# A change to a kernel

A Trainium2 kernel in raw Bass for eight cores. Each change is traced through the code before it is run; then its result is given, and at the end why.

## The inputs

From the reference program:

~~~python
kernel_name = 'mk_recurrent_d2_jaxref_1024_9b3c95'
~~~

The reference program's inputs, by name, type and shape, before any split over the cores:

~~~text
L0_attn_x: float32 [8, 4096, 1024]
L0_attn_Wk: float32 [1024, 1024]
L0_attn_Wv: float32 [1024, 1024]
L0_attn_Wr: float32 [1024, 1024]
L0_attn_Wo: float32 [1024, 1024]
L0_attn_time_decay: float32 [1024]
L0_attn_time_first: float32 [1024]
L0_ffn_w_gate: int32 [3072, 1024]
L0_ffn_w_up: int32 [3072, 1024]
L0_ffn_w_down: int32 [1024, 3072]
L1_attn_guidance_trajectories: float32 [512, 1024]
L1_ffn_weight: float32 [1024, 1024]
~~~

## The kernel

This version passes the check below. Parts that the changes do not touch are left out, as marked.

~~~python
import contextlib
import numpy as np
import ml_dtypes
import concourse.bass as bass
import concourse.mybir as mybir
from concourse.bass_utils import run_bass_kernel_spmd
F32 = mybir.dt.float32
BF16 = mybir.dt.bfloat16
I32 = mybir.dt.int32
AF = mybir.ActivationFunctionType
ALU = mybir.AluOpType
AX = mybir.AxisListType.X
S, D, HID, G = 4096, 1024, 3072, 512
T = 512
NT = T // 128
NCH = S // T
DB = D // 128
HB = HID // 128
GB = G // 128
NU = 28
NR = 4
XO = 8
KVR_BANKS = (6, 7, 0, 1, 2, 3)
def _r(t, pat, **kw):
    return t.rearrange(pat, **kw)
def window_weights():
    W = 8
    def pw(s, k):
        if s - W + k < 0 or s < 1:
            return 0.0
        w = min(s, W)
        j = k - (W - w)
        return 0.1 + 0.9 * j / (w - 1) if w > 1 else 0.1
    mcat = np.zeros((128, 256), np.float64)
    mfirst = np.zeros((128, 128), np.float64)
    for s in range(128):
        for k in range(W):
            j = s - W + 1 + k
            if j >= 0:
                mcat[j, s] = pw(128 + s, k)
                mfirst[j, s] = pw(s, k)
            else:
                mcat[128 + j, 128 + s] = pw(128 + s, k)
    return mcat.astype(np.float32), mfirst.astype(np.float32)
def build_fused():
    nc = bass.Bass("TRN2", target_bir_lowering=False)
    def dram(name, shape, dt, kind="ExternalInput"):
        return nc.dram_tensor(name, shape, dt, kind=kind).ap()
    x_in = dram("x", [S, D], F32)
    w_kvr = dram("w_kvr", [8, 128, 3072], F32)
    w_gu = dram("w_gu", [12, 128, 4096], I32)
    w_o = dram("w_o", [2, 128, 4096], F32)
    w_d = dram("w_d", [6, 128, 4096], I32)
    td_c = dram("td_c", [128, DB], F32)
    tf_c = dram("tf_c", [128, DB], F32)
    guid_d = dram("guid", [G, D], F32)
    wlT_d = dram("wlT", [D, D], F32)
    ident_d = dram("ident", [128, 128], BF16)
    mcat_d = dram("mcat", [128, 256], F32)
    mfirst_d = dram("mfirst", [128, 128], F32)
    ones_d = dram("ones", [128, 128], F32)
    out_d = dram("out", [S, D], F32, "ExternalOutput")
    b_kvr = dram("b_kvr", [8, 128, 3072], BF16, "Internal")
    b_gu = dram("b_gu", [12, 128, 4096], BF16, "Internal")
    b_o = dram("b_o", [2, 128, 4096], BF16, "Internal")
    b_d = dram("b_d", [6, 128, 4096], BF16, "Internal")
    es = contextlib.ExitStack()
    sbt = lambda name, shape, dt: es.enter_context(nc.sbuf_tensor(name, shape, dt))
    ring = [sbt("ring%d" % i, [128, 4096], BF16) for i in range(NR)]
    xbuf = [sbt("xa", [128, NT, D], F32), sbt("xb", [128, NT, D], F32)]
    xn0T = sbt("xn0T", [128, DB, T], BF16)
    kc = [sbt("kc%d" % i, [128, T], BF16) for i in range(2)]
    kvs = sbt("kvs", [128, 8, T], BF16)
    trs = sbt("trs", [128, DB, T], BF16)
    zs = [sbt("zs%d" % i, [128, T], F32) for i in range(2)]
    wkv = [sbt("wkv%d" % i, [128, T], BF16) for i in range(2)]
    h_sb = sbt("h", [128, HB, T], BF16)
    sgt = [sbt("sgt%d" % i, [128, T], BF16) for i in range(2)]
    g0 = [sbt("g0_%d" % i, [128, T], BF16) for i in range(2)]
    t1 = [sbt("t1_%d" % i, [128, T], BF16) for i in range(2)]
    xnt = [sbt("xnt%d" % i, [128, D], BF16) for i in range(2)]
    xn1T = sbt("xn1T", [128, DB, XO + T], BF16)
    eT = sbt("eT", [128, DB, T], BF16)
    dif = sbt("dif", [128, 5, D], BF16)
    exps = [sbt("exp%d" % i, [128, G], BF16) for i in range(2)]
    gwT = sbt("gwT", [128, GB, 128], BF16)
# ... lines 87 to 119 left out
    rsum = sbt("rsum", [128, 2], F32)
    gn2 = sbt("gn2", [128, GB], F32)
    ginv = sbt("ginv", [128, GB], F32)
    aw = sbt("aw", [128, DB], F32)
    awsum = sbt("awsum", [128, 1], F32)
    scaleB = sbt("scaleB", [128, 1], F32)
    rscB = sbt("rscB", [128, 1], F32)
    stmp = sbt("stmp", [128, 1], F32)
    ps = es.enter_context(nc.psum_tensor("ps", [128, 8, 512], F32))
    pt = [es_bank for es_bank in (ps[:, 4, :].bitcast(BF16), ps[:, 5, :].bitcast(BF16))]
    names = ["ident", "consts", "wl_in", "gu_in", "xin00", "xin01", "xin02", "xin03", "xin10", "xin11", "xin12", "xin13",
             "cl0", "cl1", "cl2", "cl3", "ld0", "ld1", "ld2", "ld3", "wb0", "wb1", "wb2", "wb3", "st0", "st1",
             "x0_tp", "x1_tp", "e_tp", "k_mm", "v_mm", "r_mm", "gate_mm", "up_mm", "o_mm", "du_mm", "dn_mm",
             "den_mm", "dots_mm", "gw_mm", "num_mm", "f1_mm", "g_tp", "tot_mm",
             "apre", "k_ev", "th_ev", "x0_ev", "x1_ev", "m2_a", "w_a", "sg_a", "exp_a", "g1_a", "s_ev", "g0_a",
             "gsq_a", "abs_a", "gt_ev",
             "dpre", "bs0_d", "bn0_d", "ap0_d", "t1_d", "x1_d", "bs1_d", "bn1_d", "ap1_d", "col_d", "kv_d",
             "e_d", "dif_ev", "den_d", "mc_d", "rs_d", "mg_d", "gw_ev", "tg_d", "h_d", "scan_d", "wkv_d", "out_d",
             "gnrm_d", "asum_d", "scl_d", "wp_d", "wl_d",
             "ppre", "pstep", "r0_p", "r1_p", "mag_p", "st_p", "x2_p", "ginv_p"]
    q = {n: es.enter_context(nc.semaphore(n)) for n in names}
    xin = [[q["xin%d%d" % (b, j)] for j in range(NT)] for b in range(2)]
    cl = [q["cl%d" % i] for i in range(NR)]
    ld = [q["ld%d" % i] for i in range(NR)]
    wb = [q["wb%d" % i] for i in range(NR)]
    st = [q["st0"], q["st1"]]
    def unit_bf(u):
        if u < 8:
            return b_kvr[u], 3072
        if u < 20:
            return b_gu[u - 8], 4096
        if u in (20, 24):
            return b_o[(u - 20) // 4], 4096
        return b_d[u - 21 if u < 24 else u - 22], 4096
    def unit_in(u):
        if u < 8:
            return w_kvr[u]
        if u < 20:
            return w_gu[u - 8]
        if u in (20, 24):
            return w_o[(u - 20) // 4]
        return w_d[u - 21 if u < 24 else u - 22]
    BF_FROM = (2, 3, 3, 4)
    def wait_landed(e, c, u):
        s = u % NR
        if c < BF_FROM[s]:
            e.wait_ge(cl[s], 16 * (7 * c + u // NR + 1))
        else:
            e.wait_ge(ld[s], 16 * (7 * (c - BF_FROM[s]) + u // NR + 1))
    def wait_written_back(e, c, u):
        s = u % NR
        if c == BF_FROM[s] - 1 and u >= NR:
            e.wait_ge(wb[s], 16 * (u // NR))
        elif c == BF_FROM[s] and u < NR:
            e.wait_ge(wb[s], 16 * 7)
    def wait_consumed(e, n):
        c, u = n // NU, n % NU
        if u < 8:
            e.wait_ge(q["r_mm"], 8 * c + u + 1)
        elif u < 20:
            e.wait_ge(q["up_mm"], 24 * c + 2 * (u - 8) + 2)
        elif u == 20 or u == 24:
            e.wait_ge(q["o_mm"], 8 * c + u - 16)
        elif u == 23 or u == 27:
            e.wait_ge(q["dn_mm"], 8 * c + u - 19)
        else:
            e.wait_ge(q["du_mm"], 4 * c + (u - 20 if u < 24 else u - 22))
    def xtile(c, j):
        return xbuf[c % 2][:, j, :]
    xn1_flat = _r(xn1T[:], "p b t -> p (b t)").bitcast(F32)
    eT_flat = _r(eT[:], "p b t -> p (b t)").bitcast(F32)
    dif_flat = _r(dif[:], "p a d -> p (a d)").bitcast(F32)
    guid_st = [tg[0][:], tg[1][:], xn1_flat[:, 0:D], xn1_flat[:, D:2 * D]]
    wl_st = [xbuf[1][:, j, :] for j in range(NT)] + [eT_flat[:, 0:D], eT_flat[:, D:2 * D],
                                                     dif_flat[:, 0:D], dif_flat[:, D:2 * D]]
    def sp(e):
        def load_x(c, j):
            r0 = c * T + j * 128
            e.dma_start(out=xtile(c, j), in_=x_in[r0:r0 + 128, :]).then_inc(xin[c % 2][j], 16)
        def store(t):
            e.wait_ge(q["x2_p"], t + 1)
            e.dma_start(out=out_d[t * 128:(t + 1) * 128, :], in_=tg[t % 2][:]).then_inc(st[t % 2], 16)
        def write_back(c, u):
            if 0 <= c and c == BF_FROM[u % NR] - 1:
                dst, cols = unit_bf(u)
                wait_landed(e, c, u)
                e.dma_start(out=dst, in_=ring[u % NR][:, 0:cols]).then_inc(wb[u % NR], 16)
# ... lines 207 to 236 left out
    def pool(e):
        steps = [0]
        def fence(ins):
            ins.then_inc(q["pstep"], 1)
            steps[0] += 1
            e.wait_ge(q["pstep"], steps[0])
        def rsqrt(dst, v, n, done):
            y, a = py_[:, 0:n], pa_[:, 0:n]
            fence(e.tensor_tensor(y, v, mhalf[:, 0:n], ALU.pow))
            fence(e.tensor_tensor(a, y, y, ALU.mult))
            fence(e.tensor_tensor(a, a, v, ALU.mult))
            fence(e.tensor_scalar(a, a, -0.5, 1.5, ALU.mult, ALU.add))
            ins = e.tensor_tensor(dst, y, a, ALU.mult)
            if done is None:
                fence(ins)
            else:
                ins.then_inc(q[done], 1)
        def cast(c, u):
            s = u % NR
            if c >= min(NCH, BF_FROM[s]):
                return
            _, cols = unit_bf(u)
            wait_consumed(e, c * NU + u - NR)
            wait_written_back(e, c, u)
            e.dma_start(out=ring[s][:, 0:cols], in_=unit_in(u)).then_inc(cl[s], 16)
        def first_cast(u):
            e.dma_start(out=ring[u][:, 0:3072], in_=unit_in(u)).then_inc(cl[u], 16)
        def ln0_rstd(c, j):
            e.wait_ge(q["bn0_d"], 4 * c + j + 1)
            fence(e.tensor_scalar(pv_[:, 0:1], mv0[:, j, 1:2], 1e-5, None, ALU.add))
            rsqrt(rstd0[:, j:j + 1], pv_[:, 0:1], 1, "r0_p")
        def ln1_rstd(c, j):
            e.wait_ge(q["bn1_d"], 4 * c + j + 1)
            fence(e.tensor_scalar(pv_[:, 0:1], mv1[:, j, 1:2], 1e-5, None, ALU.add))
            rsqrt(rstd1[:, j:j + 1], pv_[:, 0:1], 1, "r1_p")
        def window_stats(c):
            if c > 0:
                e.wait_ge(q["den_mm"], c)
                e.wait_ge(q["mg_d"], 4 * c)
                e.tensor_copy(w5[:, 0:1], w5[:, NT:NT + 1])
            e.wait_ge(q["m2_a"], 4 * (c + 1))
# ... lines 278 to 287 left out
        def last_add(c, i):
            t = 4 * c + i
            e.wait_ge(q["tg_d"], t + 1)
            e.tensor_tensor(tg[t % 2][:], tg[t % 2][:], xtile(c, i), ALU.add).then_inc(q["x2_p"], 1)
        def guidance_norms():
            e.wait_ge(q["gsq_a"], 4)
            fence(e.tensor_scalar(pv_[:], gn2[:], 1e-16, None, ALU.max))
            rsqrt(ginv[:], pv_[:], GB, "ginv_p")
# ... lines 296 to 299 left out
        for j in range(NT):
            ln0_rstd(0, j)
            if j > 0:
                first_cast(j)
        for c in range(NCH):
            for u in range(NU):
                if c > 0:
# ... lines 307 to 309 left out
                    elif u == 5:
                        window_stats(c - 1)
                    elif u >= 10 and u < 20 and u % 3 == 1:
                        last_add(c - 1, (u - 10) // 3)
                elif u == 10:
                    guidance_norms()
                if u == 20 and c + 1 < NCH:
                    for j in range(NT):
                        ln0_rstd(c + 1, j)
                cast(c + (u + NR) // NU, (u + NR) % NU)
        for j in range(NT):
            ln1_rstd(NCH - 1, j)
        window_stats(NCH - 1)
        for i in range(NT):
            last_add(NCH - 1, i)
    def pe(e):
        def flip(bank, src, done):
            for b in range(DB):
                m = e.transpose(pt[bank][:, b * 128:(b + 1) * 128], src(b), identb[:])
            m.then_inc(q[done], 1)
        def x0_flip(c, j):
            e.wait_ge(q["ap0_d"], 4 * c + j + 1)
            if j >= 2:
                e.wait_ge(q["x0_ev"], 4 * c + j - 1)
            elif c == 1:
                e.wait_ge(q["scl_d"], 3)
                e.wait_ge(q["gt_ev"], 4)
            elif c > 1:
                e.wait_ge(q["gw_ev"], 4 * (c - 2) + j + 3)
            flip(j % 2, lambda b: xnt[j % 2][:, b * 128:(b + 1) * 128], "x0_tp")
        def x1_flip(c, j):
            e.wait_ge(q["ap1_d"], 4 * c + j + 1)
            if j >= 2:
                e.wait_ge(q["x1_ev"], 4 * c + j - 1)
            elif c + 1 < NCH:
                e.wait_ge(q["x0_ev"], 4 * (c + 1) + j + 3)
            else:
                e.wait_ge(q["gw_ev"], 4 * (c - 1) + j + 3)
            flip(j % 2, lambda b: xnt[j % 2][:, b * 128:(b + 1) * 128], "x1_tp")
        def e_flip(c, j):
            e.wait_ge(q["e_d"], 4 * c + j + 1)
            if j >= 2:
                e.wait_ge(q["dif_ev"], 4 * c + j - 1)
            else:
                e.wait_ge(q["x1_ev"], 4 * c + j + 3)
            flip(j % 2, lambda b: eT[:, b, j * 128:(j + 1) * 128], "e_tp")
        def den(c):
            e.wait_ge(q["w_a"], c + 1)
            e.wait_ge(q["dif_ev"], 4 * c + 4)
            o = ps[:, 5, 0:NT]
            if c == 0:
                e.matmul(o[:, 0:1], mfirst[:], w5[:, 1:2], start=True, stop=True)
                e.matmul(o[:, 1:NT], mcat[:, 0:128], w5[:, 2:NT + 1], start=True, stop=False)
                m = e.matmul(o[:, 1:NT], mcat[:, 128:256], w5[:, 1:NT], start=False, stop=True)
            else:
                e.matmul(o, mcat[:, 0:128], w5[:, 1:NT + 1], start=True, stop=False)
                m = e.matmul(o, mcat[:, 128:256], w5[:, 0:NT], start=False, stop=True)
            m.then_inc(q["den_mm"], 1)
        def dots(c, i):
            if i == 0:
                e.wait_ge(q["dif_ev"], 4 * c + 4)
            elif i == 1:
                e.wait_ge(q["den_d"], 2 * c + 1)
            else:
                e.wait_ge(q["gw_ev"], 4 * c + i - 1)
            for b in range(DB):
                m = e.matmul(ps[:, 4 + i % 2, :], eT[:, b, i * 128:(i + 1) * 128], guid_nT[:, b, :],
                             start=(b == 0), stop=(b == DB - 1))
            m.then_inc(q["dots_mm"], 1)
        def f1(c, i, bank):
            t = 4 * c + i
            if bank == 6:
                if i > 0:
                    e.wait_ge(q["tg_d"], t)
                else:
                    e.wait_ge(q["k_ev"], 8 * (c + 1) + 7)
                    e.wait_ge(q["kv_d"], 8 * (c + 1) + 7)
            elif i >= 2:
                e.wait_ge(q["g1_a"], t - 1)
            if c == 0 and i == 0:
                e.wait_ge(q["wl_d"], 8)
            e.wait_ge(q["x1_ev"], t + 1)
            for b in range(DB):
                for h2 in range(2):
                    m = e.matmul(ps[:, bank + h2, :], xn1T[:, b, XO + i * 128:XO + (i + 1) * 128],
                                 wl_tern[:, b, h2 * 512:(h2 + 1) * 512], start=(b == 0), stop=(b == DB - 1))
            m.then_inc(q["f1_mm"], 1)
        def gws(c, i):
            t = 4 * c + i
            e.wait_ge(q["mg_d"], t + 1)
            for gi in range(GB):
                o = ps[:, 4 + i % 2, gi * 128:(gi + 1) * 128]
                m = e.matmul(o, exps[t % 2][:, gi * 128:(gi + 1) * 128], mg[t % 2][:, 0:128],
                             start=True, stop=(t == 0))
                if t > 0:
                    m = e.matmul(o, exps[1 - t % 2][:, gi * 128:(gi + 1) * 128],
                                 mg[1 - t % 2][:, 128:256], start=False, stop=True)
            m.then_inc(q["gw_mm"], 1)
        def num(c, i, own):
            t = 4 * c + i
            if own:
                if i > 0:
                    e.wait_ge(q["tg_d"], t)
                else:
                    e.wait_ge(q["s_ev"], 8 * (c + 1))
            else:
                e.wait_ge(q["g1_a"], t + 1)
            e.wait_ge(q["mc_d"], t + 1)
            for h2 in range(2):
                e.matmul(ps[:, 6 + h2, :], mc[t % 2][:, 0:128], dif[:, t % 5, h2 * 512:(h2 + 1) * 512],
                         start=True, stop=False)
            if t > 0:
                for h2 in range(2):
                    e.matmul(ps[0:32, 6 + h2, :], mc[1 - t % 2][:, 128:160],
                             dif[:, (t - 1) % 5, h2 * 512:(h2 + 1) * 512], start=False, stop=False)
            e.wait_ge(q["gw_ev"], t + 1)
            for gi in range(GB):
                for h2 in range(2):
                    m = e.matmul(ps[:, 6 + h2, :], gwT[:, gi, :], guidb[:, gi, h2 * 512:(h2 + 1) * 512],
                                 start=False, stop=(gi == GB - 1))
            m.then_inc(q["num_mm"], 1)
        def kvr(c):
            if c == NCH:
                for j in range(NT):
                    x1_flip(c - 1, j)
                f1(c - 1, 0, 0)
                for j in range(NT):
                    e_flip(c - 1, j)
                f1(c - 1, 1, 2)
                return
            e.wait_ge(q["x0_ev"], 4 * c + 4)
            for eb in range(DB):
                wait_landed(e, c, eb)
                wv = ring[eb % NR][:, 0:3072].rearrange("p (k i e) -> p k i e", k=3, i=DB)
                for k, done, evicted in ((0, "k_mm", "k_ev"), (1, "v_mm", "kv_d"), (2, "r_mm", "th_ev")):
                    n = 3 * eb + k
                    if n >= 6:
                        e.wait_ge(q[evicted], 8 * c + eb - 1)
                    elif c > 0 and n < 2:
                        e.wait_ge(q["s_ev"], 8 * c - 1 + n)
                    elif c > 0:
                        e.wait_ge(q["g0_a"], 8 * (c - 1) + 4 + n - 1)
                    for i in range(DB):
                        m = e.matmul(ps[:, KVR_BANKS[n % 6], :], wv[:, k, i, :], xn0T[:, i, :],
                                     start=(i == 0), stop=(i == DB - 1))
                    m.then_inc(q[done], 1)
                if c > 0:
                    if eb < 2:
                        x1_flip(c - 1, 2 * eb)
                        x1_flip(c - 1, 2 * eb + 1)
                    elif eb < 4:
                        e_flip(c - 1, 2 * eb - 4)
                        e_flip(c - 1, 2 * eb - 3)
        def ug(c):
            if c == NCH:
                L = c - 1
                den(L)
                dots(L, 0)
                dots(L, 1)
                gws(L, 0)
                num(L, 0, True)
                f1(L, 2, 0)
                dots(L, 2)
                gws(L, 1)
                num(L, 1, True)
# ... lines 475 to 481 left out
            for hb in range(HB):
# ... lines 483 to 485 left out
                wv = ring[u % NR][:].rearrange("p (b k i e) -> p b k i e", b=2, k=2, i=DB)
                for k, done, evicted in ((0, "gate_mm", "sg_a"), (1, "up_mm", "h_d")):
                    if hb >= 2:
                        e.wait_ge(q[evicted], 24 * c + hb - 1)
                    elif hb == 0 and k == 0:
                        e.wait_ge(q["th_ev"], 8 * c + 7)
                    elif hb == 0:
                        e.wait_ge(q["k_ev"], 8 * c + 8)
                    elif k == 0:
                        e.wait_ge(q["kv_d"], 8 * c + 8)
                    else:
                        e.wait_ge(q["th_ev"], 8 * c + 8)
                    for i in range(DB):
# ... lines 499 to 527 left out
        def od(c):
            for h2 in range(2):
                u = 20 + 4 * h2
                wait_landed(e, c, u)
                if h2 == 0:
                    e.wait_ge(q["out_d"], 8 * c + 8)
                wv = ring[u % NR][:].rearrange("p (i e) -> p i e", i=DB)
                for j in range(NT):
# ... lines 536 to 538 left out
                    elif c > 0:
                        e.wait_ge(q["tg_d"], 4 * c)
                    else:
                        e.wait_ge(q["kv_d"], 7)
                        e.wait_ge(q["k_ev"], 7)
                    for i in range(DB):
                        m = e.matmul(ps[:, 6 + j % 2, :], trs[:, i, j * 128:(j + 1) * 128], wv[:, i, :],
                                     start=(i == 0), stop=(i == DB - 1))
                    m.then_inc(q["o_mm"], 1)
                if h2 == 0:
                    e.wait_ge(q["h_d"], 24 * c + 24)
                elif c + 1 < NCH:
                    x0_flip(c + 1, 3)
                for v in range(3):
# ... lines 553 to 555 left out
                    for j in range(NT):
                        if v == 0 and h2 == 1:
                            e.wait_ge(q["g0_a"], 8 * c + j + 1)
                        for b in range(8):
                            m = e.matmul(ps[:, j, :], h_sb[:, 8 * v + b, j * 128:(j + 1) * 128], wv[:, b, :],
                                         start=(v == 0 and b == 0), stop=(v == 2 and b == 7))
                        if v == 2:
                            m.then_inc(q["dn_mm"], 1)
                        elif j == NT - 1:
                            m.then_inc(q["du_mm"], 1)
                    if h2 == 0 and c + 1 < NCH:
                        x0_flip(c + 1, v)
        e.wait_ge(q["ident"], 16)
        for j in range(NT):
            x0_flip(0, j)
        for c in range(NCH + 1):
            kvr(c)
            ug(c)
            if c < NCH:
                od(c)
    def dve(e):
        def ln0_stats(c, j):
            e.wait_ge(xin[c % 2][j], 16 * (c // 2 + 1))
            e.bn_stats(bst0[:, j, 0:6], xtile(c, j)[:, 0:512])
            e.bn_stats(bst0[:, j, 6:12], xtile(c, j)[:, 512:1024]).then_inc(q["bs0_d"], 1)
            e.wait_ge(q["bs0_d"], 4 * c + j + 1)
            e.bn_aggr(mv0[:, j, :], bst0[:, j, :]).then_inc(q["bn0_d"], 1)
        def ln0_apply(c, j):
            if j >= 2:
                e.wait_ge(q["x0_tp"], 4 * c + j - 1)
            elif c == 1:
                e.wait_ge(q["g_tp"], 4)
            elif c > 1:
                e.wait_ge(q["x1_tp"], 4 * (c - 2) + j + 3)
            e.wait_ge(q["r0_p"], 4 * c + j + 1)
            e.tensor_scalar(xnt[j % 2][:], xtile(c, j), mv0[:, j, 0:1], rstd0[:, j:j + 1],
                            ALU.subtract, ALU.mult).then_inc(q["ap0_d"], 1)
        def residual(c, h2, j):
            n = 8 * c + 4 * h2 + j
            half = slice(h2 * 512, (h2 + 1) * 512)
            e.wait_ge(q["g0_a"], n + 1)
            e.wait_ge(q["s_ev"], n + 1)
            e.tensor_tensor(t1[j % 2][:], kvs[:, 4 * h2 + j, :], g0[j % 2][:], ALU.mult).then_inc(q["t1_d"], 1)
            e.wait_ge(q["t1_d"], n + 1)
            e.tensor_tensor(xtile(c, j)[:, half], xtile(c, j)[:, half], t1[j % 2][:], ALU.add
                            ).then_inc(q["x1_d"], 1)
            e.wait_ge(q["x1_d"], n + 1)
            e.bn_stats(bst1[:, j, 6 * h2:6 * h2 + 6], xtile(c, j)[:, half]).then_inc(q["bs1_d"], 1)
            if h2 == 1:
                e.wait_ge(q["bs1_d"], n + 1)
                e.bn_aggr(mv1[:, j, :], bst1[:, j, :]).then_inc(q["bn1_d"], 1)
        def ln1_apply(c, j):
            if j >= 2:
                e.wait_ge(q["x1_tp"], 4 * c + j - 1)
            elif c + 1 < NCH:
                e.wait_ge(q["x0_tp"], 4 * (c + 1) + j + 3)
            e.wait_ge(q["r1_p"], 4 * c + j + 1)
            e.tensor_scalar(xnt[j % 2][:], xtile(c, j), mv1[:, j, 0:1], rstd1[:, j:j + 1],
                            ALU.subtract, ALU.mult).then_inc(q["ap1_d"], 1)
        def diffs(c, j):
            e.wait_ge(q["x1_ev"], 4 * c + j + 1)
            a = XO + j * 128
            e.tensor_tensor(eT[:, :, j * 128:(j + 1) * 128], xn1T[:, :, a:a + 128], xn1T[:, :, a - 1:a + 127],
                            ALU.subtract).then_inc(q["e_d"], 1)
        def dif_evict(c, j):
            t = 4 * c + j
            e.wait_ge(q["e_tp"], t + 1)
            e.tensor_copy(dif[:, t % 5, :], pt[j % 2]).then_inc(q["dif_ev"], 1)
        def kv(c, eb):
            e.wait_ge(q["k_ev"], 8 * c + eb + 1)
            e.wait_ge(q["v_mm"], 8 * c + eb + 1)
            e.tensor_tensor(kvs[:, eb, :], ps[:, KVR_BANKS[(3 * eb + 1) % 6], :], kc[eb % 2][:], ALU.mult
                            ).then_inc(q["kv_d"], 1)
        def recur(c, eb):
            n = 8 * c + eb
            z = zs[eb % 2]
            e.wait_ge(q["kv_d"], n + 1)
            e.tensor_tensor_scan(z[:], dec[:, eb:eb + 1].broadcast_to([128, T]), kvs[:, eb, :],
                                 zcarry[:, eb:eb + 1], ALU.mult, ALU.add).then_inc(q["scan_d"], 1)
            e.wait_ge(q["scan_d"], n + 1)
            e.scalar_tensor_tensor(wkv[eb % 2][:, 0:1], kvs[:, eb, 0:1], eu[:, eb:eb + 1], zcarry[:, eb:eb + 1],
                                   ALU.mult, ALU.add)
            e.scalar_tensor_tensor(wkv[eb % 2][:, 1:T], kvs[:, eb, 1:T], eu[:, eb:eb + 1], z[:, 0:T - 1],
                                   ALU.mult, ALU.add).then_inc(q["wkv_d"], 1)
            e.wait_ge(q["wkv_d"], n + 1)
            e.tensor_copy(zcarry[:, eb:eb + 1], z[:, T - 1:T])
            e.wait_ge(q["th_ev"], n + 1)
            e.scalar_tensor_tensor(trs[:, eb, :], trs[:, eb, :], 1.0, wkv[eb % 2][:], ALU.add, ALU.mult
                                   ).then_inc(q["out_d"], 1)
        def window_matrix(c, i):
            t = 4 * c + i
            e.wait_ge(q["st_p"], c + 1)
            if t >= 2:
                e.wait_ge(q["num_mm"], t)
            if t == 0:
                e.tensor_scalar(mc[0][:, 128:160], mcat[:, 128:160], c1s[:, 0:1], None, ALU.mult)
                e.tensor_scalar(mc[0][:, 0:128], mfirst[:], c1s[:, 0:1], None, ALU.mult).then_inc(q["mc_d"], 1)
            else:
                e.tensor_scalar(mc[t % 2][:], mcat[:, 0:160], c1s[:, i:i + 1], None, ALU.mult).then_inc(q["mc_d"], 1)
        def softmax_matrix(c, i):
            t = 4 * c + i
            e.wait_ge(q["exp_a"], t + 1)
            e.reciprocal(rsum[:, t % 2:t % 2 + 1], sume[:, t % 2:t % 2 + 1]).then_inc(q["rs_d"], 1)
            e.wait_ge(q["rs_d"], t + 1)
            if t >= 2:
                e.wait_ge(q["gw_mm"], t)
            r, c2 = rsum[:, t % 2:t % 2 + 1], c2s[:, i:i + 1]
            if t == 0:
                e.tensor_scalar(mg[0][:, 128:256], mcat[:, 128:256], r, c2, ALU.mult, ALU.mult)
                e.tensor_scalar(mg[0][:, 0:128], mfirst[:], r, c2, ALU.mult, ALU.mult).then_inc(q["mg_d"], 1)
            else:
                e.tensor_scalar(mg[t % 2][:], mcat[:], r, c2, ALU.mult, ALU.mult).then_inc(q["mg_d"], 1)
        def gw_evict(c, i):
            t = 4 * c + i
            e.wait_ge(q["gw_mm"], t + 1)
            if t > 0:
                e.wait_ge(q["num_mm"], t)
            e.tensor_copy(gwT[:], ps[:, 4 + i % 2, :].rearrange("p (g t) -> p g t", g=GB)).then_inc(q["gw_ev"], 1)
        def window_sum(c):
            e.wait_ge(q["den_mm"], c + 1)
            e.tensor_scalar_max(rden[:], ps[:, 5, 0:NT], 1e-8).then_inc(q["den_d"], 1)
            e.wait_ge(q["den_d"], 2 * c + 1)
            e.reciprocal(rden[:], rden[:]).then_inc(q["den_d"], 1)
        def trajectory(c, i):
            t = 4 * c + i
            e.wait_ge(q["num_mm"], t + 1)
            e.wait_ge(q["g1_a"], t + 1)
            e.wait_ge(q["den_d"], 2 * c + 2)
            if t >= 2:
                e.wait_ge(st[t % 2], 16 * (t // 2))
            e.scalar_tensor_tensor(tg[t % 2][:], _r(ps[:, 6:8, :], "p a b -> p (a b)"), rden[:, i:i + 1], g1[:],
                                   ALU.mult, ALU.mult).then_inc(q["tg_d"], 1)
        def kvr(c):
            if c > 0:
                L = c - 1
                if L > 0:
                    e.tensor_copy(xn1T[:, :, XO - 1:XO], xn1T[:, :, XO + T - 1:XO + T]).then_inc(q["col_d"], 1)
                for j in range(3):
                    residual(L, 1, j)
                ln1_apply(L, 0)
                residual(L, 1, 3)
                ln1_apply(L, 1)
            if c == NCH:
                ln1_apply(L, 2)
                ln1_apply(L, 3)
                for j in range(NT):
                    diffs(L, j)
                for j in range(NT):
                    dif_evict(L, j)
                return
            if c == 0:
                for eb in range(DB):
                    kv(c, eb)
                return
            kv(c, 0)
            ln1_apply(L, 2)
            ln1_apply(L, 3)
            diffs(L, 0)
            diffs(L, 1)
            kv(c, 1)
            diffs(L, 2)
            diffs(L, 3)
            kv(c, 2)
            dif_evict(L, 0)
            dif_evict(L, 1)
            kv(c, 3)
            dif_evict(L, 2)
            dif_evict(L, 3)
            for eb in range(4, DB):
                kv(c, eb)
        def ug(c):
            L = c - 1
            if c == NCH:
                window_matrix(L, 0)
                window_sum(L)
                for i in range(NT):
                    softmax_matrix(L, i)
                    gw_evict(L, i)
                    if i + 1 < NT:
                        window_matrix(L, i + 1)
                    trajectory(L, i)
                return
            for hb in range(HB):
                n = 24 * c + hb
                e.wait_ge(q["sg_a"], n + 1)
                e.wait_ge(q["up_mm"], n + 1)
                e.tensor_tensor(h_sb[:, hb, :], ps[:, (2 * hb + 1) % 4, :], sgt[hb % 2][:], ALU.mult
                                ).then_inc(q["h_d"], 1)
                if hb % 2 == 0 and hb < 16:
                    recur(c, hb // 2)
                if c > 0:
                    i, at = hb // 6, hb % 6
                    if hb == 0:
                        window_sum(L)
                    if at == 0:
                        window_matrix(L, i)
                    elif at == 1:
                        softmax_matrix(L, i)
                    elif at == 3:
                        gw_evict(L, i)
                    elif at == 4:
                        trajectory(L, i)
                else:
                    prep(hb)
        def prep(hb):
            if 6 <= hb < 10:
# ... lines 762 to 768 left out
                else:
                    e.wait_ge(q["x0_tp"], gi + 3)
                e.tensor_scalar(xnt[gi % 2][:], guid_st[gi], ginv[:, gi:gi + 1], None, ALU.mult
                                ).then_inc(q["gnrm_d"], 1)
# ... lines 773 to 785 left out
            elif hb >= 16:
# ... lines 787 to 790 left out
                e.tensor_scalar(wl_tern[:, i, :], wl_st[i], rscB[:, 0:1], 0.5, ALU.mult, ALU.is_gt)
                e.tensor_scalar(xnt[i % 2][:], wl_st[i], rscB[:, 0:1], -0.5, ALU.mult, ALU.is_lt).then_inc(q["wp_d"], 1)
                e.wait_ge(q["wp_d"], i + 1)
                e.tensor_tensor(wl_tern[:, i, :], wl_tern[:, i, :], xnt[i % 2][:], ALU.subtract).then_inc(q["wl_d"], 1)
        def od(c):
            if c + 1 < NCH:
                ln0_stats(c + 1, 0)
                ln0_stats(c + 1, 1)
# ... lines 799 to 804 left out
            residual(c, 0, 1)
            if c + 1 < NCH:
                ln0_apply(c + 1, 3)
            residual(c, 0, 2)
# ... lines 809 to 813 left out
        for j in range(NT):
            ln0_apply(0, j)
        for c in range(NCH + 1):
            kvr(c)
            if c == 0:
                e.wait_ge(q["apre"], 2)
                e.wait_ge(q["consts"], 80)
            ug(c)
            if c < NCH:
                od(c)
    def act(e):
        def x0_evict(c, j):
            e.wait_ge(q["x0_tp"], 4 * c + j + 1)
            e.copy(xn0T[:, :, j * 128:(j + 1) * 128], _r(pt[j % 2], "p (i t) -> p i t", i=DB)
                   ).then_inc(q["x0_ev"], 1)
        def x1_evict(c, j):
            e.wait_ge(q["x1_tp"], 4 * c + j + 1)
            if j == 3 and c > 0:
                e.wait_ge(q["col_d"], c)
            a = XO + j * 128
            e.copy(xn1T[:, :, a:a + 128], _r(pt[j % 2], "p (i t) -> p i t", i=DB)).then_inc(q["x1_ev"], 1)
        def square(c, j):
            t = 4 * c + j
            e.wait_ge(q["dif_ev"], t + 1)
            if j == 0 and c > 0:
                e.wait_ge(q["st_p"], c)
                e.wait_ge(q["tg_d"], 4 * c)
            if t > 0:
                e.wait_ge(q["m2_a"], t)
            e.activation(g1[:], dif[:, t % 5, :], AF.Square, accum_out=m2[:, j:j + 1]).then_inc(q["m2_a"], 1)
        def weights(c):
            e.wait_ge(q["mag_p"], c + 1)
            e.activation(w5[:, 1:NT + 1], mag[:], AF.Tanh, scale=2.0).then_inc(q["w_a"], 1)
        def softmax_exp(c, i):
            t = 4 * c + i
            e.wait_ge(q["dots_mm"], t + 1)
            e.wait_ge(q["st_p"], c + 1)
            if t >= 2:
                e.wait_ge(q["gw_mm"], t)
                e.wait_ge(q["rs_d"], t - 1)
            e.activation(exps[t % 2][:], ps[:, 4 + i % 2, :], AF.Exp, scale=esc[:, i:i + 1],
                         accum_out=sume[:, t % 2:t % 2 + 1]).then_inc(q["exp_a"], 1)
        def gate1(c, i, bank):
            t = 4 * c + i
            e.wait_ge(q["f1_mm"], t + 1)
            if i > 0:
                e.wait_ge(q["tg_d"], t)
            else:
                e.wait_ge(q["m2_a"], 4 * c + 4)
            e.activation(g1[:], _r(ps[:, bank:bank + 2, :], "p a b -> p (a b)"), AF.Silu, scale=scaleB[:, 0:1]
                         ).then_inc(q["g1_a"], 1)
        def down_gate(c, h2, j):
            n = 8 * c + 4 * h2 + j
            e.wait_ge(q["dn_mm"], n + 1)
            if n >= 2:
                e.wait_ge(q["t1_d"], n - 1)
            e.activation(g0[j % 2][:], ps[:, j, :], AF.Silu, scale=1.0 / 16129.0).then_inc(q["g0_a"], 1)
        def attn_evict(c, h2, j):
            n = 8 * c + 4 * h2 + j
            e.wait_ge(q["o_mm"], n + 1)
            e.activation(kvs[:, 4 * h2 + j, :], ps[:, 6 + j % 2, :], AF.Copy, scale=0.5).then_inc(q["s_ev"], 1)
        def kvr(c):
            L = c - 1
            if c == NCH:
                for j in range(NT):
                    x1_evict(L, j)
                for j in range(NT):
                    square(L, j)
                weights(L)
                return
            for eb in range(DB):
                n = 8 * c + eb
                e.wait_ge(q["k_mm"], n + 1)
                if n >= 2:
                    e.wait_ge(q["kv_d"], n - 1)
                e.copy(kc[eb % 2][:], ps[:, KVR_BANKS[3 * eb % 6], :]).then_inc(q["k_ev"], 1)
                e.wait_ge(q["r_mm"], n + 1)
                if eb == 0 and c > 0:
                    e.wait_ge(q["o_mm"], 8 * c)
                e.activation(trs[:, eb, :], ps[:, KVR_BANKS[(3 * eb + 2) % 6], :], AF.Tanh, scale=0.5
                             ).then_inc(q["th_ev"], 1)
                if c > 0:
                    if eb < 2:
                        x1_evict(L, 2 * eb)
                        x1_evict(L, 2 * eb + 1)
                    elif 3 <= eb < 5:
                        square(L, 2 * eb - 6)
                        square(L, 2 * eb - 5)
                    elif eb == 6:
                        weights(L)
        def ug(c):
            L = c - 1
            if c == NCH:
                gate1(L, 0, 0)
                softmax_exp(L, 0)
                softmax_exp(L, 1)
                gate1(L, 1, 2)
                softmax_exp(L, 2)
                gate1(L, 2, 0)
                softmax_exp(L, 3)
                gate1(L, 3, 2)
                return
            for hb in range(HB):
                n = 24 * c + hb
                if c > 0:
                    if hb % 6 == 1:
                        softmax_exp(L, hb // 6)
                    elif hb % 6 == 2:
                        gate1(L, hb // 6, 6)
                else:
                    prep(hb)
                e.wait_ge(q["gate_mm"], n + 1)
                if n >= 2:
                    e.wait_ge(q["h_d"], n - 1)
                e.activation(sgt[hb % 2][:], ps[:, 2 * hb % 4, :], AF.Silu, scale=1.0 / 127.0
                             ).then_inc(q["sg_a"], 1)
        def prep(hb):
            if 2 <= hb < 6:
                k = hb - 2
                if k == 0:
                    e.wait_ge(q["gu_in"], 16 * GB)
                else:
                    e.wait_ge(q["gsq_a"], k)
                e.activation(g1[:], guid_st[k], AF.Square, accum_out=gn2[:, k:k + 1]).then_inc(q["gsq_a"], 1)
            elif 6 <= hb < 14:
                k = hb - 6
                if k == 0:
                    e.wait_ge(q["wl_in"], 16 * DB)
                    e.wait_ge(q["gsq_a"], 4)
                else:
                    e.wait_ge(q["abs_a"], k)
                e.activation(g1[:], wl_st[k], AF.Abs, accum_out=aw[:, k:k + 1]).then_inc(q["abs_a"], 1)
# ... lines 946 to 990 left out
    def blocks(w, dt):
        w = np.asarray(w, dt)
        o, i = w.shape
        return w.reshape(o // 128, 128, i // 128, 128).transpose(0, 3, 2, 1)
    def halves(w, dt):
        w = np.asarray(w, dt)
        o, i = w.shape
        return w.reshape(2, o // 2, i // 128, 128).transpose(0, 3, 2, 1)
# ... lines 999 to 1015 left out
_NC_CACHE = {}
def kernel(**inputs):
    x = np.asarray(inputs["L0_attn_x"], np.float32)
    B = x.shape[0]
# ... lines 1020 to 1031 left out
~~~

## The check

Each version is built for the chip and then run in the instruction-level simulator with its race detector on. The run must end, and the outputs must be finite and agree with the reference within bounds. A version can fail by a data race, a semaphore race, a deadlock, NaN or inf, wrong values, a read of memory that it has not written, or a refusal by the build. The simulator fills memory that was never written with NaN and refuses most reads of bytes that still belong to an earlier tile.

## Change 1, to the kernel above

~~~diff
--- before.py
+++ after.py
@@ -64,6 +64,7 @@
     b_gu = dram("b_gu", [12, 128, 4096], BF16, "Internal")
     b_o = dram("b_o", [2, 128, 4096], BF16, "Internal")
     b_d = dram("b_d", [6, 128, 4096], BF16, "Internal")
+    row_d = dram("row", [1, D], BF16, "Internal")
     es = contextlib.ExitStack()
     sbt = lambda name, shape, dt: es.enter_context(nc.sbuf_tensor(name, shape, dt))
     ring = [sbt("ring%d" % i, [128, 4096], BF16) for i in range(NR)]
@@ -129,12 +130,12 @@
     pt = [es_bank for es_bank in (ps[:, 4, :].bitcast(BF16), ps[:, 5, :].bitcast(BF16))]
     names = ["ident", "consts", "wl_in", "gu_in", "xin00", "xin01", "xin02", "xin03", "xin10", "xin11", "xin12", "xin13",
              "cl0", "cl1", "cl2", "cl3", "ld0", "ld1", "ld2", "ld3", "wb0", "wb1", "wb2", "wb3", "st0", "st1",
-             "x0_tp", "x1_tp", "e_tp", "k_mm", "v_mm", "r_mm", "gate_mm", "up_mm", "o_mm", "du_mm", "dn_mm",
+             "x0_tp", "x1_tp", "sh0", "sh1", "cr0", "cr1", "row", "k_mm", "v_mm", "r_mm", "gate_mm", "up_mm", "o_mm", "du_mm", "dn_mm",
              "den_mm", "dots_mm", "gw_mm", "num_mm", "f1_mm", "g_tp", "tot_mm",
              "apre", "k_ev", "th_ev", "x0_ev", "x1_ev", "m2_a", "w_a", "sg_a", "exp_a", "g1_a", "s_ev", "g0_a",
              "gsq_a", "abs_a", "gt_ev",
              "dpre", "bs0_d", "bn0_d", "ap0_d", "t1_d", "x1_d", "bs1_d", "bn1_d", "ap1_d", "col_d", "kv_d",
-             "e_d", "dif_ev", "den_d", "mc_d", "rs_d", "mg_d", "gw_ev", "tg_d", "h_d", "scan_d", "wkv_d", "out_d",
+             "row0_d", "e_d", "dif_d", "den_d", "mc_d", "rs_d", "mg_d", "gw_ev", "tg_d", "h_d", "scan_d", "wkv_d", "out_d",
              "gnrm_d", "asum_d", "scl_d", "wp_d", "wl_d",
              "ppre", "pstep", "r0_p", "r1_p", "mag_p", "st_p", "x2_p", "ginv_p"]
     q = {n: es.enter_context(nc.semaphore(n)) for n in names}
@@ -143,6 +144,8 @@
     ld = [q["ld%d" % i] for i in range(NR)]
     wb = [q["wb%d" % i] for i in range(NR)]
     st = [q["st0"], q["st1"]]
+    sh = [q["sh0"], q["sh1"]]
+    cr = [q["cr0"], q["cr1"]]
     def unit_bf(u):
         if u < 8:
             return b_kvr[u], 3072
@@ -346,16 +349,9 @@
             else:
                 e.wait_ge(q["gw_ev"], 4 * (c - 1) + j + 3)
             flip(j % 2, lambda b: xnt[j % 2][:, b * 128:(b + 1) * 128], "x1_tp")
-        def e_flip(c, j):
-            e.wait_ge(q["e_d"], 4 * c + j + 1)
-            if j >= 2:
-                e.wait_ge(q["dif_ev"], 4 * c + j - 1)
-            else:
-                e.wait_ge(q["x1_ev"], 4 * c + j + 3)
-            flip(j % 2, lambda b: eT[:, b, j * 128:(j + 1) * 128], "e_tp")
         def den(c):
             e.wait_ge(q["w_a"], c + 1)
-            e.wait_ge(q["dif_ev"], 4 * c + 4)
+            e.wait_ge(q["x1_ev"], 4 * c + 4)
             o = ps[:, 5, 0:NT]
             if c == 0:
                 e.matmul(o[:, 0:1], mfirst[:], w5[:, 1:2], start=True, stop=True)
@@ -367,7 +363,8 @@
             m.then_inc(q["den_mm"], 1)
         def dots(c, i):
             if i == 0:
-                e.wait_ge(q["dif_ev"], 4 * c + 4)
+                e.wait_ge(q["x1_ev"], 4 * c + 4)
+                e.wait_ge(q["e_d"], 4 * c + 4)
             elif i == 1:
                 e.wait_ge(q["den_d"], 2 * c + 1)
             else:
@@ -433,8 +430,6 @@
                 for j in range(NT):
                     x1_flip(c - 1, j)
                 f1(c - 1, 0, 0)
-                for j in range(NT):
-                    e_flip(c - 1, j)
                 f1(c - 1, 1, 2)
                 return
             e.wait_ge(q["x0_ev"], 4 * c + 4)
@@ -454,12 +449,11 @@
                                      start=(i == 0), stop=(i == DB - 1))
                     m.then_inc(q[done], 1)
                 if c > 0:
-                    if eb < 2:
-                        x1_flip(c - 1, 2 * eb)
-                        x1_flip(c - 1, 2 * eb + 1)
-                    elif eb < 4:
-                        e_flip(c - 1, 2 * eb - 4)
-                        e_flip(c - 1, 2 * eb - 3)
+                    if eb == 0:
+                        x1_flip(c - 1, 0)
+                        x1_flip(c - 1, 1)
+                    elif eb < 3:
+                        x1_flip(c - 1, eb + 1)
         def ug(c):
             if c == NCH:
                 L = c - 1
@@ -587,6 +581,7 @@
                 e.wait_ge(q["g_tp"], 4)
             elif c > 1:
                 e.wait_ge(q["x1_tp"], 4 * (c - 2) + j + 3)
+                e.wait_ge(cr[j], 16 * 2 * (c - 1))
             e.wait_ge(q["r0_p"], 4 * c + j + 1)
             e.tensor_scalar(xnt[j % 2][:], xtile(c, j), mv0[:, j, 0:1], rstd0[:, j:j + 1],
                             ALU.subtract, ALU.mult).then_inc(q["ap0_d"], 1)
@@ -607,6 +602,10 @@
         def ln1_apply(c, j):
             if j >= 2:
                 e.wait_ge(q["x1_tp"], 4 * c + j - 1)
+                e.wait_ge(q["dif_d"], 4 * c + j - 1)
+                e.wait_ge(cr[j % 2], 16 * (2 * c + 1))
+            elif c + 1 == NCH:
+                e.wait_ge(cr[j], 16 * 2 * c)
             elif c + 1 < NCH:
                 e.wait_ge(q["x0_tp"], 4 * (c + 1) + j + 3)
             e.wait_ge(q["r1_p"], 4 * c + j + 1)
@@ -617,10 +616,16 @@
             a = XO + j * 128
             e.tensor_tensor(eT[:, :, j * 128:(j + 1) * 128], xn1T[:, :, a:a + 128], xn1T[:, :, a - 1:a + 127],
                             ALU.subtract).then_inc(q["e_d"], 1)
-        def dif_evict(c, j):
+        def token_diffs(c, j):
             t = 4 * c + j
-            e.wait_ge(q["e_tp"], t + 1)
-            e.tensor_copy(dif[:, t % 5, :], pt[j % 2]).then_inc(q["dif_ev"], 1)
+            e.wait_ge(sh[j % 2], 32 * (2 * c + j // 2 + 1))
+            if j > 0:
+                e.wait_ge(cr[(j - 1) % 2], 16 * (2 * c + (j - 1) // 2 + 1))
+            elif c > 0:
+                e.wait_ge(q["row"], 16 * c)
+            else:
+                e.wait_ge(q["row0_d"], 1)
+            e.tensor_tensor(dif[:, t % 5, :], xnt[j % 2][:], dif[:, t % 5, :], ALU.subtract).then_inc(q["dif_d"], 1)
         def kv(c, eb):
             e.wait_ge(q["k_ev"], 8 * c + eb + 1)
             e.wait_ge(q["v_mm"], 8 * c + eb + 1)
@@ -690,37 +695,41 @@
                 L = c - 1
                 if L > 0:
                     e.tensor_copy(xn1T[:, :, XO - 1:XO], xn1T[:, :, XO + T - 1:XO + T]).then_inc(q["col_d"], 1)
+                else:
+                    e.memset(dif[0:1, 0, :], 0.0).then_inc(q["row0_d"], 1)
                 for j in range(3):
                     residual(L, 1, j)
                 ln1_apply(L, 0)
                 residual(L, 1, 3)
                 ln1_apply(L, 1)
             if c == NCH:
+                token_diffs(L, 0)
                 ln1_apply(L, 2)
+                token_diffs(L, 1)
                 ln1_apply(L, 3)
+                token_diffs(L, 2)
+                token_diffs(L, 3)
                 for j in range(NT):
                     diffs(L, j)
-                for j in range(NT):
-                    dif_evict(L, j)
                 return
             if c == 0:
                 for eb in range(DB):
                     kv(c, eb)
                 return
             kv(c, 0)
+            token_diffs(L, 0)
             ln1_apply(L, 2)
+            token_diffs(L, 1)
             ln1_apply(L, 3)
+            kv(c, 1)
             diffs(L, 0)
             diffs(L, 1)
-            kv(c, 1)
+            kv(c, 2)
+            token_diffs(L, 2)
+            token_diffs(L, 3)
             diffs(L, 2)
+            kv(c, 3)
             diffs(L, 3)
-            kv(c, 2)
-            dif_evict(L, 0)
-            dif_evict(L, 1)
-            kv(c, 3)
-            dif_evict(L, 2)
-            dif_evict(L, 3)
             for eb in range(4, DB):
                 kv(c, eb)
         def ug(c):
@@ -832,9 +841,27 @@
                 e.wait_ge(q["col_d"], c)
             a = XO + j * 128
             e.copy(xn1T[:, :, a:a + 128], _r(pt[j % 2], "p (i t) -> p i t", i=DB)).then_inc(q["x1_ev"], 1)
+        def shift(c, j):
+            t = 4 * c + j
+            if t >= 5:
+                e.wait_ge(q["num_mm"], t - 3)
+            if j == 0 and c > 0:
+                e.wait_ge(cr[1], 16 * 2 * c)
+                e.dma_start(out=dif[0:1, t % 5, :], in_=row_d).then_inc(q["row"], 16)
+            e.wait_ge(q["ap1_d"], t + 1)
+            e.dma_start(out=dif[1:113, t % 5, :], in_=xnt[j % 2][0:112, :]).then_inc(sh[j % 2], 16)
+            e.dma_start(out=dif[113:128, t % 5, :], in_=xnt[j % 2][112:127, :]).then_inc(sh[j % 2], 16)
+            if j < 3:
+                if t >= 4:
+                    e.wait_ge(q["num_mm"], t - 2)
+                e.dma_start(out=dif[0:1, (t + 1) % 5, :], in_=xnt[j % 2][127:128, :]).then_inc(cr[j % 2], 16)
+            elif c + 1 < NCH:
+                if c > 0:
+                    e.wait_ge(q["row"], 16 * c)
+                e.dma_start(out=row_d, in_=xnt[j % 2][127:128, :]).then_inc(cr[j % 2], 16)
         def square(c, j):
             t = 4 * c + j
-            e.wait_ge(q["dif_ev"], t + 1)
+            e.wait_ge(q["dif_d"], t + 1)
             if j == 0 and c > 0:
                 e.wait_ge(q["st_p"], c)
                 e.wait_ge(q["tg_d"], 4 * c)
@@ -876,6 +903,7 @@
             L = c - 1
             if c == NCH:
                 for j in range(NT):
+                    shift(L, j)
                     x1_evict(L, j)
                 for j in range(NT):
                     square(L, j)
@@ -893,9 +921,14 @@
                 e.activation(trs[:, eb, :], ps[:, KVR_BANKS[(3 * eb + 2) % 6], :], AF.Tanh, scale=0.5
                              ).then_inc(q["th_ev"], 1)
                 if c > 0:
-                    if eb < 2:
-                        x1_evict(L, 2 * eb)
-                        x1_evict(L, 2 * eb + 1)
+                    if eb == 0:
+                        shift(L, 0)
+                        shift(L, 1)
+                        x1_evict(L, 0)
+                        x1_evict(L, 1)
+                    elif eb < 3:
+                        shift(L, eb + 1)
+                        x1_evict(L, eb + 1)
                     elif 3 <= eb < 5:
                         square(L, 2 * eb - 6)
                         square(L, 2 * eb - 5)
~~~

### Trace

1. The hunks in order.
 - Scratch `row_d` `[1, D]` BF16 in DRAM is added.
 - Semaphores `e_tp` and `dif_ev` go; `sh0`, `sh1`, `cr0`, `cr1`, `row`, `row0_d`, `dif_d` come.
 - PE loses `e_flip` (PSUM banks 4 and 5). `den` and `dots` now wait on `x1_ev` and `e_d`, and `x1_flip` moves to eb 0, 0, 1, 2.
 - DVE: `ln0_apply` and `ln1_apply` gain waits on `cr` and `dif_d`; `dif_evict` becomes `token_diffs`; a `memset` of `dif[0:1, 0, :]` is added; `kvr` is reordered.
 - ACT: `shift` issues DMAs `xnt` to `dif`, `xnt` to `row_d`, `row_d` to `dif`; `square` waits on `dif_d`; evictions are re-spaced.

2. Values. `xnt[j % 2]` has one token per partition. `dif[1:113] <- xnt[0:112]` and `dif[113:128] <- xnt[112:127]` put token p-1 on partitions 1 to 127. Row 0 comes from the previous tile's row 127, from `row_d` across chunks, or from zero at token 0. `token_diffs` computes `xnt - dif` in place, which is token minus previous token. The old route transposed `eT`, a difference of the same bf16 values taken after a transpose, so the numbers agree up to the seed column of `xn1T`, whose initialisation is in an omitted line.

3. Legality. `dif[0:1, t % 5, :]`, `row_d` and `xnt[..][127:128, :]` are all `[1, 1024]` bf16, so no cast is involved and DMAs from ACT need none. The Trainium skill's SBUF page warns against partition steps in later dims; here the partition is dim 0 alone. Both inputs of `token_diffs` are SBUF from partition 0, so the quadrant hazard does not arise. Semaphores grow by five, with roughly a hundred in use of the 256 on the core, of which some are reserved.

4. Does `sh` admit a premature wait? Two DMAs per tile add 32. Tile j waits `32 * (2 * c + j // 2 + 1)`: c=0, j=0 gives 32 on `sh0`; j=2 gives 64; c=7, j=3 gives 512 on `sh1`. The DMA page warns that two DMAs in flight on one semaphore can blend counts. Within a tile the wait is for the full sum. Between tiles 0 and 2, `shift(2)` waits `ap1_d`, and `ln1_apply(2)` first waits `dif_d >= 4c+1`, which follows the tile 0 wait. Across chunks, DVE passes `token_diffs(c-1, 2)` and `(c-1, 3)` before the next `ap1_d`. No blend is possible.

5. The same question for `cr`. `cr[0]` gets j=0 and j=2; `cr[1]` gets j=1 and, for c < 7, j=3. Thus 32 per chunk. `token_diffs(1)` waits `cr[0]` at 16*(2c+1), `token_diffs(2)` waits `cr[1]` at 16*(2c+1), `token_diffs(3)` waits `cr[0]` at 16*(2c+2). Tile 2's carry cannot start before tile 0's landed because of `e.wait_ge(cr[j % 2], 16 * (2 * c + 1))` in `ln1_apply`; tile 3 likewise on `cr[1]`. The j=3 write of chunk c-1 is separated from j=1 of chunk c by `e.wait_ge(cr[1], 16 * 2 * c)` in `shift(c, 0)`. In chunk 7 `cr[1]` lacks its second increment; the only wait there is 16*15, reached by j=1 (28 halves... counted as 14 from chunks 0 to 6, plus 1).

6. `row_d`. Chunk 0, j=3 writes it; chunk 1, j=0 reads after `cr[1] >= 32`. Chunk 1, j=3 overwrites after `row >= 16`. `row` rises once per chunk from chunk 1, so `16 * c` in `token_diffs` is exact. The read in chunk 7 waits `cr[1] >= 224`, seven chunks of two. Written before read, and read before overwritten.

7. Can a shift overwrite a live `dif` slot? Slot t%5 was tile t-5, read by `num(t-5)` and, as the predecessor, `num(t-4)`. `num_mm >= t-3` covers both. For the carry into slot (t+1)%5 the last reader is `num(t-3)`, covered by `num_mm >= t-2`. At t=4 the carry reaches slot 0 and needs `num_mm >= 2`; the guard `t >= 4` includes it. The row DMA at t=4 goes to slot 4, which nothing used: `dif_flat[:, 0:2D]` in fp32 is 8192 bytes, that is slots 0 to 3. `square(t-5)` precedes those nums through `m2_a`, `st_p`, `mc_d`.

8. Start-up bytes. Slots 0 to 3 held `wl_st[6]` and `wl_st[7]`. Their DVE reads lie in `prep` of `ug(0)`, before `ln1_apply(0, 0)` in the DVE's queue, and `wp_d` is waited for there. Shift DMAs for t=0 start only after `ap1_d >= 1`. The `memset` touches partition 0 of slot 0 while the shift touches partitions 1 to 127; `row0_d` orders the memset before `token_diffs(0, 0)`.

9. Reuse of `xnt`. Readers of an LN1 tile are PE's flip, two or three DMAs, and `token_diffs`. `ln1_apply` at j >= 2 waits `x1_tp`, `dif_d` and `cr`; `dif_d` implies `sh`. The next owner of tiles 2 and 3 of chunk c is `ln0_apply(c+2, 0/1)`, waiting `x1_tp` and `cr[j] >= 32*(c+1)`; `sh` was waited for by an earlier DVE instruction. For chunk 7 there is no LN0 between, and `cr[j] >= 16*14` covers chunk 6's carries and row write. Does `token_diffs` read `xnt` after its own engine's write with no fence? `sh` is raised by DMAs issued after ACT saw `ap1_d >= t+1`, so the order is carried.

10. PSUM. With `e_flip` gone, the last user of banks 4 and 5 before `den` is `x1_flip(2/3)`. `den` into bank 5 waits `x1_ev >= 4c+4`, which covers the ACT read; `dots(0)` into bank 4 waits the same, `dots(1)` waits `den_d`. `eT` reaches `dots` through `e_d >= 4c+4`. Overwriting `eT` next chunk follows `trajectory`, which waited `num_mm`, later than those `dots` on PE. `num` still gets `dif` through `dif_d`, `m2_a`, `st_p`, `mc_d`.

11. Deadlock, middle chunk c=3, L=2.
 - ACT eb 0 emits `k_ev`, `th_ev`, then shifts 0 and 1: `num_mm >= 5`, `6`, `7` are met since `ug(2)` ended chunk 1 at 8, and `ap1_d` 9 and 10 come from the DVE preamble. PE flips 0 and 1 after eb 0, ACT evicts.
 - DVE: `kv(0)`, `token_diffs(0)` on `sh0`, `ln1_apply(2)`, `token_diffs(1)`, `ln1_apply(3)`; of the shifts and flips these need only 0 and 1.
 - PE eb 1 needs only its landed weights and `g0_a`; then flip 2 needs `ap1_d` 11 and `x1_ev` 9. PE eb 2 needs `k_ev`, `kv_d`, `th_ev` of eb 0.
 - DVE `kv(1)`, diffs 0 and 1, `kv(2)`: ACT's eb 2 `k_ev` waits `kv_d` for eb 0. ACT eb 2 issues shift 3 (`num_mm >= 8`, `row >= 32`) and evicts flip 3.
 - `token_diffs(2)`, `(3)`, `diffs(2)`, `kv(3)` follow: eb 3's `k_ev` needs `kv_d` of eb 1, and eb 3's v matmul needs `kv_d` of eb 1. `diffs(3)` needs `x1_ev` 12. Squares at eb 3 and 4 find `dif_d` complete.
 There is no cycle.

12. Tail. At c == NCH, ACT alternates shift and evict; DVE does `token_diffs(0)`, `ln1_apply(2)`, `token_diffs(1)`, `ln1_apply(3)`. t=30 needs `num_mm >= 28`, met after `ug(7)`. PE runs flips 0 to 3 and then `f1`; `f1(7, 1, 2)` needs `x1_ev` 30, reached by ACT without PE's help beyond flip 1.

13. Omitted parts. The placement of `ln1_rstd` in `pool` is not printed, but LN1 tile 3 was formerly needed at eb 1 and now at eb 2, so the demand is later. Whether an unseen line names a removed semaphore cannot be told.

14. Forecast: a pass. The riskiest new access is the DMA read of `xnt` row 127 beside the next normalisation into that buffer; `e.wait_ge(cr[j % 2], 16 * (2 * c + 1))` and its siblings in `ln0_apply` and the last-chunk branch close it.

Verdict before the run: it passes the check (chance of passing: 88 in 100).

### Result

The version passed the check. It also gave the right result on a Trainium2 chip.

## Why change 1 passed

A near version failed with a data race:

~~~text
RaceCondition: Single-core race (core 0)
WRITE(xnt1) without proper synchronization with prior op READ(xnt1) that updates cr1 to 224, but this WRITE only waited on cr1 >= 208. The prior op is SDMA packets on HWDGE queue of Activation (qActDynamicHW) engines 0 (#90 on engine 0).
Prior Instruction I-16417 : ACT DMACopy out=[dt.bfloat16@row_set:[[1024, 1], [1, 1024]]] in=[dt.bfloat16@xnt1_set+130048:[[1024, 1], [1, 1024]]] queue=qActDynamicHW mode=Copy oob_is_err=True cce_op=AluOpType.bypass single_packet=False ant_dge_precooked=True  update:S[cr1]+=16
[cut]
~~~

From that version to this one:

~~~diff
--- before.py
+++ after.py
@@ -605,4 +605,6 @@
                 e.wait_ge(q["dif_d"], 4 * c + j - 1)
                 e.wait_ge(cr[j % 2], 16 * (2 * c + 1))
+            elif c + 1 == NCH:
+                e.wait_ge(cr[j], 16 * 2 * c)
             elif c + 1 < NCH:
                 e.wait_ge(q["x0_tp"], 4 * (c + 1) + j + 3)
~~~

The place most easily broken is the reuse of `xnt[1]` at chunk 7. Its row 127 is read by the Activation-queue DMA `e.dma_start(out=row_d, in_=xnt[j % 2][127:128, :])` of chunk 6, tile 3. Each of chunks 0 to 6 adds two increments to `cr[1]`, so that DMA brings it to 14 × 16 = 224.

For chunks below 7, `ln1_apply` on tile 1 needs nothing more: `ln0_apply(c + 1, 1)` waits `16 * 2 * c` on `cr[1]`, and for chunk 0, whose `ln0_apply(1, 1)` has no such wait, there is no earlier carry. No LN0 pass follows `ln0_apply(7, ...)`, which waited only 192. The last wait on `cr[1]` by DVE before `ln1_apply(7, 1)` is `token_diffs(6, 2)`, 16 × 13 = 208.

The near version lacked `e.wait_ge(cr[j], 16 * 2 * c)` and raced exactly there: a write of `xnt1` that had waited 208, against a read that "updates cr1 to 224". With c = 7 the added wait is 224. The wait of 224 in `shift(7, 0)` holds ACT, not DVE. For `xnt[0]`, `token_diffs(6, 3)` had already waited 224 on `cr[0]`, so only tile 1 was exposed. The message decides the rule, that a DVE write must wait for the earlier DMA's read; the Trainium skill's DMA page says completion is known only from the full semaphore count.

The trace in hindsight. The forecast was right. Step 9 decided it: "For chunk 7 there is no LN0 between", closed with 16 × 14 = 224, the count in the message.

Step 5 is false in "the only wait there is 16*15": chunk 7 also waits 224 on `cr[1]` in `shift(7, 0)` and `ln1_apply(7, 1)`, and 240 stands in both `token_diffs(7, 2)` and `ln1_apply(7, 3)`. Its "28 halves" is also false: 14 increments, plus 1, make 15.

Steps 2, 8 and 13 leaned on left-out lines: the `xn1T` seed column, part of `prep`, and `ln1_rstd` placement. The pass and the chip result settle those doubts for this version.

To carry over. When DMA reads replace on-chip readers of a reused buffer, recount the reuse waits for the last trip separately, where the stage that used to carry the wait no longer runs.
